# A change to a kernel

A Trainium2 kernel in raw Bass. Each change is traced through the code before it is run; then its result is given, and at the end why.

## The inputs

From the reference program:

~~~python
kernel_name = 'mk_gnn_resnorm_d1_gnn_r8_9e3543'
~~~

The reference program's inputs, by name, type and shape:

~~~text
x: float32 [384, 1024]
src: int32 [6144]
dst: int32 [6144]
edge_type_5: int32 [6144]
L0_gnn_edge_type_weights: float32 [4]
L0_gnn_wq: float32 [1024, 1024]
L0_gnn_bq: float32 [1024]
L0_gnn_wk: float32 [1024, 1024]
L0_gnn_bk: float32 [1024]
L0_gnn_wv: float32 [1024, 1024]
L0_gnn_bv: float32 [1024]
L0_gnn_wiq: float32 [1024, 1024]
L0_gnn_biq: float32 [1024]
L0_gnn_wik: float32 [1024, 1024]
L0_gnn_bik: float32 [1024]
L0_gnn_wiv: float32 [1024, 1024]
L0_gnn_biv: float32 [1024]
L0_gnn_wo: float32 [1024, 1024]
L0_gnn_bo: float32 [1024]
~~~

## The kernel

This version passes the check below. Parts that the changes do not touch are left out, as marked.

~~~python
from contextlib import ExitStack
import concourse.bass as bass
import numpy as np
from concourse import mybir
F32 = mybir.dt.float32
F32R = mybir.dt.float32r
BF16 = mybir.dt.bfloat16
FP16 = mybir.dt.float16
I32 = mybir.dt.int32
ACT = mybir.ActivationFunctionType
ALU = mybir.AluOpType
AX_X = mybir.AxisListType.X
ds = bass.ds
P = 128
N = 384
NT = N // P
F = 1024
KT = F // P
HEADS = 16
D = F // HEADS
PAIRS = HEADS // 2
HALF = 512
ETYPES = 4
LN_EPS = 1e-5
E = 6144
CHUNKS = E // P
GC = 8
GROUPS = CHUNKS // GC
GE = GC * P
WC = 4
WINDOWS = CHUNKS // WC
BEYOND = float(1 << 18)
RING = 4
L1_TILES = 3 * KT
IV_TILE = L1_TILES
PAIR_TILE = IV_TILE + KT
WO_TILE = PAIR_TILE + 2 * PAIRS
TILES = WO_TILE + KT
LAST_TILES = TILES - RING
SCORE_PLACES = (3, 4, 5)
TRANSPOSES_FROM, VALUES_FROM = 2, 5
LEAD = 2
FIRST_COLS = 448
SHARED_TILES = 2
WARM_UP = 16
HALVES = (slice(0, HALF), slice(HALF, F))
V2_PIECES = [[(2 * n + h, HALVES[h]) for h in range(2)] for n in range(NT)]
OUT_PIECES = [[(6, HALVES[0]), (7, HALVES[1])], [(0, HALVES[0]), (1, HALVES[1])],
              [(2, HALVES[0]), (3, slice(HALF, F - HALF // 2)), (4, slice(F - HALF // 2, F))]]
NEG = -3.0e38
SCALE = 1.0 / 8.0
def pool_cols(t):
    return slice(HALF, HALF + HALF // 2) if t else slice(0, FIRST_COLS)
def gnn_layer(nc, x_t, x_rows, weights, bias_cols, bias_rows, edge_weights, edge_cols, edge_rows,
              key_rows, mask_cells, out):
    with ExitStack() as ctx:
        def sb(name, shape, dt):
            return ctx.enter_context(nc.sbuf_tensor(name, shape, dt))
        def sem(name):
            return ctx.enter_context(nc.semaphore(name))
        x_hi, x_lo = sb("x_hi", [P, KT, N], F32R), sb("x_lo", [P, KT, N], F32R)
        att_hi, att_lo = x_hi, x_lo
        h_hi, h_lo = sb("h_hi", [P, L1_TILES, N], F32R), sb("h_lo", [P, L1_TILES, N], F32R)
# ... lines 64 to 67 left out
        w_raw = sb("w_raw", [P, RING, F], F32)
        w_hi, w_lo = sb("w_hi", [P, RING, F], F32R), sb("w_lo", [P, RING, F], F32R)
        v2 = sb("v2", [P, NT, F], F32)
        vp = sb("vp", [P, 2, NT, 6 * D], F32R)
        EVEN_HIGH, EVEN_LOW, ODD_LOW, ODD_HIGH, ZERO, ODD_AGAIN = range(6)
# ... lines 73 to 84 left out
        h_hi_flat, h_lo_flat = (h[:, :, :].rearrange("p b n -> p (b n)") for h in (h_hi, h_lo))
        def w_part(t, s, cols):
            if isinstance(t, int) and t >= LAST_TILES:
                place = slice((t - LAST_TILES) * F + cols.start, (t - LAST_TILES) * F + cols.stop)
                return h_hi_flat[:, place], h_lo_flat[:, place]
            return w_hi[:, s, cols], w_lo[:, s, cols]
        def x_raw(k):
            return v2_flat[:, N * k:N * (k + 1)]
        keyb = probs[:, :, :].rearrange("p a b -> p (a b)")[:, 0:2 * GE].rearrange("p (s e) -> p s e", s=2)
# ... lines 94 to 97 left out
        ec = sb("ec", [P, 3, CHUNKS], I32)
        er = sb("er", [CHUNKS, 2, P], I32)
# ... lines 100 to 104 left out
        ew, ew_abs, ew_exp, ew_ln, ew_pos, soft = (
            sb(n, [P, ETYPES], F32) for n in ("ew", "ew_abs", "ew_exp", "ew_ln", "ew_pos", "soft"))
        zeros = sb("zeros", [P, P], F32)
        att_half, att_sum = (sb(n, [P, N], F32)[:, :] for n in ("att_half", "att_sum"))
        bank = [ctx.enter_context(nc.psum_tensor(f"bank{i}", [P, HALF], F32)) for i in range(8)]
        acc = bank[6:8]
        score_bank = [bank[i] for i in (0, 1, 2, 3, 0, 1)]
        def pt_bank(a, g):
            if isinstance(a, int) and a == PAIRS - 1:
                return bank[(2, 3)[g % 2]]
            return bank[(0, 2, 3)[g % 3]]
        out_bank = [bank[i] for i in (4, 5)]
        def v_pair(a):
            return v2[:, :, ds(a * P, P)].rearrange("p n (h d) -> p n h d", h=2)
        def v_slots(par, first, last):
            step = last - first
            return vp[:, par, :, :].rearrange("p n (z d) -> p n z d", z=6)[:, :, first:last + 1:step, :]
        raw_loaded = [sem(f"raw_loaded{s}") for s in range(RING)]
        x_loaded = [sem(f"x_loaded{s}") for s in range(KT)]
        small_loaded = sem("small_loaded")
        edges_loaded = sem("edges_loaded")
# ... lines 126 to 130 left out
        rows_loaded = sem("rows_loaded")
        res_loaded = sem("res_loaded")
        biv_loaded, bo_loaded = sem("biv_loaded"), sem("bo_loaded")
        x_hi_done, x_lo_done = sem("x_hi_done"), sem("x_lo_done")
        w_hi_done, w_lo_dve, w_lo_pool = sem("w_hi_done"), sem("w_lo_dve"), sem("w_lo_pool")
        q_doubled = sem("q_doubled")
        first_half_hi, first_half_lo = sem("first_half_hi"), sem("first_half_lo")
        tile_done = sem("tile_done")
        acc_hi = sem("acc_hi")
        acc_free = sem("acc_free")
        consts = sem("consts")
        consts_dve = sem("consts_dve")
        edge_prep = sem("edge_prep")
# ... lines 144 to 162 left out
        def _(sp):
            def first_tile(s):
                sp.dma_start(w_raw[:, s, :], weights[s, :, :]).then_inc(raw_loaded[s], 16)
            def load_tile(t, s):
                sp.wait_ge(w_hi_done, t - RING + 1)
                if t - RING >= PAIR_TILE:
                    sp.wait_ge(w_lo_pool, t - RING + 1 - PAIR_TILE + SHARED_TILES)
                else:
                    sp.wait_ge(w_lo_dve, t - RING + 1)
                    if t < RING + SHARED_TILES:
                        sp.wait_ge(w_lo_pool, t - RING + 1)
                sp.dma_start(w_raw[:, s, :], weights[ds(t, 1), :, :].rearrange("a p n -> (a p) n"))\
                  .then_inc(raw_loaded[s], 16)
            def load_rows(g, slot):
                sp.dma_start(keyb[:, slot, :], key_rows[ds(g, 1), :].to_broadcast([P, GE]))\
                  .then_inc(rows_loaded, 16)
            first_tile(0)
            for k in range(KT):
                sp.dma_start(x_raw(k), x_t[:, k, :]).then_inc(x_loaded[k], 16)
            first_tile(1)
            sp.dma_start(bcol[:, :], bias_cols).then_inc(small_loaded, 16)
            sp.wait_ge(edge_prep, 1)
            sp.dma_start(key_rows.rearrange("g (c e) -> (g c) e", e=P), er_key[:, :]).then_inc(scratch_stored, 16)
            first_tile(2)
            sp.wait_ge(scratch_stored, 16)
            load_rows(0, 0)
            first_tile(3)
            for s in range(RING):
                load_tile(RING + s, s)
            load_rows(1, 1)
            sp.wait_ge(table_made, 1)
            sp.dma_start(mask_cells.rearrange("(t p n) a -> p t (n a)", t=NT, p=P), mask[:, :, :])\
              .then_inc(table_filled, 16)
            for t in range(2 * RING, TILES):
                load_tile(t, t % RING)
                g, s = divmod(t, RING)
                if s == 1 and g < GROUPS:
                    sp.wait_ge(rows_loaded, 16 * g)
                    sp.wait_ge(cells_ready, g - 1)
                    load_rows(g, g % 2)
                if t == IV_TILE + RING + LEAD:
                    sp.wait_ge(cells_ready, GROUPS)
                    sp.dma_start(res[:, :, :], x_rows).then_inc(res_loaded, 16)
                    sp.dma_start(bo_row, bias_rows[1:2, :].to_broadcast([P, F])).then_inc(bo_loaded, 16)
                if t == RING * GROUPS - 1:
                    sp.dma_start(row[:, :], bias_rows[0:1, :].to_broadcast([P, F])).then_inc(biv_loaded, 16)
            for n in range(NT):
                for h, half in enumerate(HALVES):
                    if n < NT - 1:
                        sp.wait_ge(out_act, 2 * n + h + 1)
                    else:
                        sp.wait_ge((out_dve, out_act)[h], (1, 2 * n + 1)[h])
                    sp.dma_start(out[n * P:(n + 1) * P, half], res[:, n, half]).then_inc(stored, 16)
            sp.wait_ge(stored, 16 * 2 * NT)
        @block.gpsimd
        def _(pool):
# ... lines 219 to 221 left out
            nc.gpsimd.affine_select(out=later[:, :], in_=later[:, :], compare_op=ALU.is_gt, fill=0.0, base=0,
                                    pattern=[[1, WC * P]], channel_multiplier=-1).then_inc(consts, 1)
            nc.gpsimd.affine_select(out=ident[:, :], in_=ident[:, :], compare_op=ALU.not_equal, fill=1.0, base=0,
                                    pattern=[[1, P]], channel_multiplier=-1).then_inc(consts, 1)
            def low_part(t, s):
                pool.wait_ge(w_hi_done, t + 1)
                cols = pool_cols(t) if isinstance(t, int) and t < SHARED_TILES else slice(0, F)
                hi, lo = w_part(t, s, cols)
                nc.gpsimd.tensor_tensor(lo, w_raw[:, s, cols], hi.bitcast(F32), ALU.subtract)\
                    .then_inc(w_lo_pool, 1)
            def v_low(a, par):
                pool.wait_ge(vp_hi_done, a + 1)
                highs, lows = v_slots(par, EVEN_HIGH, ODD_HIGH), v_slots(par, EVEN_LOW, ODD_LOW)
                for n in range(NT):
                    nc.gpsimd.tensor_tensor(lows[:, n, :, :], v_pair(a)[:, n, :, :],
                                            highs[:, n, :, :].bitcast(F32), ALU.subtract)
                nc.gpsimd.tensor_copy(v_slots(par, ODD_AGAIN - 1, ODD_AGAIN)[:, :, 1, :],
                                      highs[:, :, 1, :].bitcast(F32)).then_inc(vp_done, 1)
            def att_low(a):
                pool.wait_ge(att_hi_done, a + 1)
                nc.gpsimd.tensor_tensor(att_lo[:, ds(a, 1), :].rearrange("p a n -> p (a n)"), att_sum,
                                        att_hi[:, ds(a, 1), :].rearrange("p a n -> p (a n)").bitcast(F32),
                                        ALU.subtract).then_inc(att_lo_done, 1)
            for t in range(SHARED_TILES):
                low_part(t, t)
            pool.wait_ge(table_filled, 16)
            pool.wait_ge(values_ready, 1)
            for w in range(WINDOWS):
                if w % (GC // WC) == 0:
                    pool.wait_ge(cells_ready, w // (GC // WC) + 1)
                if w:
# ... lines 253 to 267 left out
            def step(j, par):
                t = PAIR_TILE + 2 * j
                s0 = (2 * par + LEAD) % RING
                if not (isinstance(j, int) and j == 0):
                    v_low(j - 1, 1 - par)
                    pool.wait_ge(probs_ready, 2 * NT * j)
                low_part(t + LEAD, s0)
                if not (isinstance(j, int) and j < 2):
                    att_low(j - 2)
                low_part(t + LEAD + 1, s0 + 1)
# ... lines 278 to 287 left out
                    att_low(PAIRS - 2)
                if i == RING - 1:
                    att_low(PAIRS - 1)
                low_part(LAST_TILES + i, i)
        @block.scalar
        def _(act):
            act.dma_start(er[:, :, :], edge_rows).then_inc(edges_loaded, 16)
            act.dma_start(ec[:, :, :], edge_cols).then_inc(edges_loaded, 16)
            act.dma_start(ew[:, :], edge_weights.to_broadcast([P, ETYPES])).then_inc(small_loaded, 16)
            act.wait_ge(consts_dve, 1)
            nc.scalar.activation(std[:, 0:1], zeros[:, 0:1], ACT.Copy)
            def high_part(t, s, raws):
                act.wait_ge(raw_loaded[s], 16 * raws)
                nc.scalar.activation(w_part(t, s, slice(0, F))[0], w_raw[:, s, :], ACT.Copy).then_inc(w_hi_done, 1)
            def split(t, s, raws):
                act.wait_ge(tile_done, t - RING + 1)
                high_part(t, s, raws)
            high_part(0, 0, 1)
            for k in range(KT):
                act.wait_ge(x_loaded[k], 16)
                nc.scalar.activation(x_hi[:, k, :], x_raw(k), ACT.Copy).then_inc(x_hi_done, 1)
            act.wait_ge(raw_loaded[1], 16)
            for half, done in zip(HALVES, (first_half_hi, w_hi_done)):
                nc.scalar.activation(w_hi[:, 1, half], w_raw[:, 1, half], ACT.Copy).then_inc(done, 1)
            act.wait_ge(small_loaded, 32)
            nc.scalar.activation(ew_abs[:, :], ew[:, :], ACT.Abs).then_inc(act_step, 1)
            act.wait_ge(act_step, 1)
            nc.scalar.activation(ew_exp[:, :], ew_abs[:, :], ACT.Exp, scale=-1.0).then_inc(act_step, 1)
            act.wait_ge(act_step, 2)
            nc.scalar.activation(ew_ln[:, :], ew_exp[:, :], ACT.Ln, bias=1.0).then_inc(softplus_ln, 1)
            def group(g, first=False):
                for s in range(RING):
                    t = RING * g + s
                    late = first and s < LEAD
                    if not late:
                        high_part(t + LEAD, (s + LEAD) % RING, g + 1 + (s + LEAD) // RING)
                    act.wait_ge(tile_done, t + 1)
                    nc.scalar.activation(h_hi[:, ds(t, 1), :].rearrange("p a n -> p (a n)"), acc[s % 2][:, 0:N],
                                         ACT.Identity, bias=bcol[:, ds(t, 1)]).then_inc(acc_hi, 1)
                    if late:
                        high_part(t + LEAD, s + LEAD, 1)
            group(0, first=True)
            with act.Fori(1, GROUPS) as g:
                group(g)
            for t in range(IV_TILE, PAIR_TILE):
                split(t + LEAD, (t + LEAD) % RING, (t + LEAD) // RING + 1)
            def evacuate(t, u, slot, which):
                act.wait_ge(tile_done, t + 1)
                for h in range(2):
                    here = slice(h * D, (h + 1) * D)
                    ins = nc.scalar.activation((q_high, k_parts)[which][here, 2 * slot + h, :],
                                               acc[which][here, 0:N], ACT.Identity, bias=bcol[here, ds(u, 1)])
                ins.then_inc(acc_hi, 1)
            def double(par, h):
                here, there = slice(h * D, (h + 1) * D), slice((1 - h) * D, (2 - h) * D)
                nc.scalar.activation(q_high[there, 2 * par + h, :], q_high[here, 2 * par + h, :].bitcast(F32),
                                     ACT.Copy).then_inc(q_doubled, 1)
            def att_half_out(a, h):
                pe_groups = 2 * NT * a + (NT + NT * h)
                act.wait_ge(pv_done, pe_groups)
                here, there = slice(h * D, (h + 1) * D), slice((1 - h) * D, (2 - h) * D)
                nc.scalar.activation(att_half[here, :], out_bank[h][there, 0:N], ACT.Copy).then_inc(half_done, 1)
            def att_high(a):
                act.wait_ge(sum_done, 2 * a + 2)
                nc.scalar.activation(att_hi[:, ds(a, 1), :].rearrange("p a n -> p (a n)"), att_sum,
                                     ACT.Copy).then_inc(att_hi_done, 1)
            def v_high(a, par):
                nc.scalar.activation(v_slots(par, EVEN_HIGH, ODD_HIGH), v_pair(a), ACT.Copy).then_inc(vp_hi_done, 1)
            def exps(a, tiles=range(2 * NT)):
                for i in tiles:
                    act.wait_ge(masked, 2 * NT * a + (i + 1))
                    nc.scalar.activation(probs[:, i, :], probs[:, i, :], ACT.Exp, bias=neg_max[:, i:i + 1],
                                         scale=-1.0, accum_out=row_sum[:, i:i + 1]).then_inc(exp_done, 1)
            def pt_high(a, groups):
                for g in groups:
                    act.wait_ge(pt_ready, 2 * NT * a + (g + 1))
                    if g >= NT:
                        act.wait_ge(pv_done, 2 * NT * a + (g - NT + 1))
                    nc.scalar.activation(pt_hi[:, g % 3, :], pt_bank(a, g)[:, 0:N], ACT.Copy)\
                        .then_inc(pt_hi_done, 1)
            def step(j, par, first=0):
                t = PAIR_TILE + 2 * j
                a = j - 1
# ... lines 371 to 374 left out
                if attend:
                    if isinstance(j, int) and a == 0:
                        act.wait_ge(v2_ready, 2 * NT)
                    v_high(a, 1 - par)
                    if isinstance(j, int) and j < 2:
# ... lines 380 to 385 left out
                evacuate(t, L1_TILES + 2 * j, par, 0)
                act.wait_ge(acc_hi, L1_TILES + 1 + 2 * j)
                for h in range(2):
                    if attend:
# ... lines 390 to 410 left out
            exps(a, range(3, 6))
            act.wait_ge(tile_done, WO_TILE)
            for i in range(RING):
                if i == 1:
# ... lines 415 to 425 left out
            for n in range(NT):
                act.wait_ge(var_ready, n + 1)
                nc.scalar.activation(std[:, n:n + 1], mean_var[:, n, 1:2], ACT.Sqrt, bias=LN_EPS)\
                    .then_inc(std_ready, 1)
                act.wait_ge(rstd_ready, n + 1)
                for half in HALVES if n < NT - 1 else HALVES[1:]:
                    nc.scalar.activation(res[:, n, half], res[:, n, half], ACT.Identity, bias=shift[:, n:n + 1],
                                         scale=rstd[:, n:n + 1]).then_inc(out_act, 1)
        @block.vector
        def _(dve):
            steps = [0, 0]
            def then_settle(ins):
                steps[1] += 1
                ins.then_inc(dve_step, 1)
                dve.wait_ge(dve_step, steps[0] + steps[1])
            def new_part(before):
                steps[0], steps[1] = before, 0
            nc.vector.memset(zeros[:, :], 0.0).then_inc(consts_dve, 1)
            nc.vector.memset(vp[:, :, :, ZERO * D:(ZERO + 1) * D].bitcast(F32), 0.0).then_inc(acc_free, 2)
            nc.vector.memset(mask[:, :, :], NEG)
            dve.wait_ge(edges_loaded, 32)
            nc.vector.scalar_tensor_tensor(out=er_key[:, :], in0=er[:, 0, :], scalar=float(N), in1=er[:, 1, :],
                                           op0=ALU.mult, op1=ALU.add).then_inc(edge_prep, 1)
            def low_part(t, s):
                dve.wait_ge(w_hi_done, t + 1)
                cols = slice(pool_cols(t).stop, F) if isinstance(t, int) and t < SHARED_TILES else slice(0, F)
                hi, lo = w_part(t, s, cols)
                nc.vector.tensor_tensor(lo, w_raw[:, s, cols], hi.bitcast(F32), ALU.subtract)\
                    .then_inc(w_lo_dve, 1)
            low_part(0, 0)
            for k in range(KT):
                dve.wait_ge(x_hi_done, k + 1)
                nc.vector.tensor_tensor(x_lo[:, k, :], x_raw(k), x_hi[:, k, :].bitcast(F32),
                                        ALU.subtract).then_inc(x_lo_done, 1)
            half = HALVES[0]
            dve.wait_ge(first_half_hi, 1)
            nc.vector.tensor_tensor(w_lo[:, 1, half], w_raw[:, 1, half], w_hi[:, 1, half].bitcast(F32),
                                    ALU.subtract).then_inc(first_half_lo, 1)
            low_part(1, 1)
            dve.wait_ge(consts, 2)
            then_settle(nc.vector.scalar_tensor_tensor(out=key[:, :], in0=ec[:, 0, :], scalar=float(N),
                                                       in1=ec[:, 1, :], op0=ALU.mult, op1=ALU.add))
            def value_table():
                then_settle(nc.vector.tensor_scalar(ew_pos[:, :], ew[:, :], 0.0, None, ALU.max))
                dve.wait_ge(softplus_ln, 1)
                then_settle(nc.vector.tensor_tensor(soft[:, :], ew_ln[:, :], ew_pos[:, :], ALU.add))
                then_settle(nc.vector.tensor_scalar(soft[:, :], soft[:, :], 1.0 / SCALE, None, ALU.mult))
                for t in range(NT):
                    block_t = mask[:, t, t * P:(t + 1) * P]
                    ins = nc.vector.tensor_scalar(block_t, ident[:, :], 0.0, NEG, ALU.is_equal, ALU.mult)
                then_settle(ins)
                for t in range(NT):
                    block_t = mask[:, t, t * P:(t + 1) * P]
                    ins = nc.vector.scalar_tensor_tensor(out=block_t, in0=ident[:, :],
                                                         scalar=soft[:, ETYPES - 1:ETYPES], in1=block_t,
                                                         op0=ALU.mult, op1=ALU.add)
                ins.then_inc(table_made, 1)
                for c in range(ETYPES + 1):
                    w = (c - 1) % ETYPES
                    ins = nc.vector.tensor_scalar(one_value[:, c, :], ec[:, 2, :], float(c), soft[:, w:w + 1],
                                                  ALU.is_equal, ALU.mult)
                then_settle(ins)
                nc.vector.reduce_sum(cell_value[:, :], one_value[:, :, :].rearrange("p v c -> p c v"), axis=AX_X)\
                    .then_inc(values_ready, 1)
            def count_later(g, slot, chunks):
                for c in chunks:
                    n = P * (WC - c % WC)
                    nc.vector.scalar_tensor_tensor(
                        out=unread[:, c, 0:n],
                        in0=keyb[:, slot, P * c:P * c + n].rearrange("p a e -> p (a e)"),
                        scalar=key[:, ds(GC * g + c, 1)], in1=later[:, 0:n],
                        op0=ALU.is_equal, op1=ALU.mult, accum_out=n_later[:, ds(GC * g + c, 1)]).then_inc(dve_step, 1)
                    steps[1] += 1
            def choose_cells(g):
                mine = ds(GC * g, GC)
                dve.wait_ge(dve_step, steps[0] + steps[1])
                nc.vector.scalar_tensor_tensor(out=cell[:, mine], in0=n_later[:, mine], scalar=BEYOND,
                                               in1=key[:, mine], op0=ALU.mult, op1=ALU.add)\
                    .then_inc(cells_ready, 1)
            def evacuate(t, s):
                dve.wait_ge(acc_hi, t + 1)
                nc.vector.scalar_tensor_tensor(
                    out=h_lo[:, ds(t, 1), :].rearrange("p a n -> p (a n)"), in0=acc[s % 2][:, 0:N],
                    scalar=bcol[:, ds(t, 1)],
                    in1=h_hi[:, ds(t, 1), :].rearrange("p a n -> p (a n)").bitcast(F32),
                    op0=ALU.add, op1=ALU.subtract).then_inc(acc_free, 1)
            dve.wait_ge(small_loaded, 32)
            def group(g, slot, first=False):
                t = RING * g
                for s in range(RING):
                    low_part(t + LEAD + s, (LEAD + s) % RING)
                    if s == 0:
                        dve.wait_ge(rows_loaded, 16 * g + 16)
                    if not first:
                        count_later(g, slot, range(2 * s, 2 * s + 1))
                    evacuate(t + s, s)
                    if first and s == 1:
                        value_table()
                    count_later(g, slot, range(2 * s, 2 * s + 2) if first else range(2 * s + 1, 2 * s + 2))
                choose_cells(g)
            group(0, ds(0, 1), first=True)
            before = steps[1]
            STEPS_PER_GROUP = GC
            with dve.Fori(1, GROUPS) as g:
# ... lines 530 to 533 left out
            def lows(t):
                low_part(t + LEAD, (t + LEAD) % RING)
            for t in range(IV_TILE, PAIR_TILE - LEAD):
                lows(t)
            dve.wait_ge(biv_loaded, 16)
            for n in range(NT):
                for h in range(2):
                    if 2 * n + h < 5:
                        dve.wait_ge(v2_acc, 2 * n + h + 1)
                    else:
                        dve.wait_ge(tile_done, PAIR_TILE)
                    nc.vector.tensor_tensor(v2[:, n, h * HALF:(h + 1) * HALF], bank[2 * n + h][:, :],
                                            row[:, h * HALF:(h + 1) * HALF], ALU.add).then_inc(v2_ready, 1)
            def evacuate_pair(u, slot, which):
                dve.wait_ge(acc_hi, u + 1)
                for h in range(2):
                    here, there = slice(h * D, (h + 1) * D), slice((1 - h) * D, (2 - h) * D)
                    low = k_parts[there, 2 * slot + h, :] if which else q_low[slot][here, :]
                    ins = nc.vector.scalar_tensor_tensor(
                        out=low, in0=acc[which][here, 0:N], scalar=bcol[here, ds(u, 1)],
                        in1=(q_high, k_parts)[which][here, 2 * slot + h, :].bitcast(F32),
                        op0=ALU.add, op1=ALU.subtract)
                ins.then_inc(acc_free, 1)
            def add_halves(a, h):
                dve.wait_ge(half_done, 2 * a + (h + 1))
                if h == 0 and not (isinstance(a, int) and a == 0):
                    dve.wait_ge(att_lo_done, a)
                here = slice(h * D, (h + 1) * D)
                nc.vector.tensor_tensor(att_sum[here, :], out_bank[h][here, 0:N], att_half[here, :], ALU.add)\
                    .then_inc(sum_done, 1)
            def mask_scores(a, i):
                dve.wait_ge(scores_ready, 2 * NT * a + (i + 1))
                dve.sem_inc(scores_seen, 1)
                nc.vector.tensor_tensor_reduce(out=probs[:, i, :], in0=score_bank[i][:, 0:N], in1=mask[:, i // 2, :],
                                               scale=-SCALE, scalar=3.0e38, op0=ALU.add, op1=ALU.min,
                                               accum_out=neg_max[:, i:i + 1]).then_inc(masked, 1)
            def normalise(a, tiles):
                dve.wait_ge(exp_done, 2 * NT * a + (tiles[-1] + 1))
                cols = slice(tiles[0], tiles[-1] + 1, 2)
                then_settle(nc.vector.reciprocal(row_inv[:, cols], row_sum[:, cols]))
                for i in tiles:
                    nc.vector.tensor_scalar(probs[:, i, :], probs[:, i, :], row_inv[:, i:i + 1], None,
                                            ALU.mult).then_inc(probs_ready, 1)
            def pt_low(a, groups):
                for g in groups:
                    dve.wait_ge(pt_hi_done, 2 * NT * a + (g + 1))
                    nc.vector.tensor_tensor(pt_lo[:, g % 3, :], pt_bank(a, g)[:, 0:N],
                                            pt_hi[:, g % 3, :].bitcast(F32), ALU.subtract)\
                        .then_inc(pt_lo_done, 1)
# ... lines 583 to 616 left out
            SOFTMAX_STEPS = 4
# ... lines 618 to 632 left out
            for n in range(NT):
                for i, (b, cols) in enumerate(OUT_PIECES[n]):
                    part = res[:, n, cols]
                    dve.wait_ge(y_ready, 2 * n + i + 1)
                    then_settle(nc.vector.tensor_tensor(part, bank[b][:, 0:cols.stop - cols.start], part, ALU.add))
                    ins = nc.vector.bn_stats(stats[:, n, 6 * i:6 * i + 6], part)
                then_settle(ins)
                nc.vector.bn_aggr(mean_var[:, n, :], stats[:, n, 0:6 * i + 6]).then_inc(var_ready, 1)
                dve.wait_ge(std_ready, n + 1)
                then_settle(nc.vector.reciprocal(rstd[:, n:n + 1], std[:, n:n + 1]))
                nc.vector.scalar_tensor_tensor(out=shift[:, n:n + 1], in0=mean_var[:, n, 0:1], scalar=-1.0,
# ... lines 644 to 646 left out
            nc.vector.tensor_scalar(left, left, mean_var[:, n, 0:1], rstd[:, n:n + 1],
                                    ALU.subtract, ALU.mult).then_inc(out_dve, 1)
        @block.tensor
        def _(pe):
            def tile_ready(t, pair_tile=False):
                if pair_tile:
                    pe.wait_ge(w_lo_pool, t + 1 - PAIR_TILE + SHARED_TILES)
                else:
                    pe.wait_ge(w_lo_dve, t + 1)
                    if isinstance(t, int) and t < SHARED_TILES:
                        pe.wait_ge(w_lo_pool, t + 1)
            def by_outputs(out_ps, s, k, moving_hi, moving_lo):
                cols = slice(k * P, (k + 1) * P)
                pe.matmul(out_ps, w_hi[:, s, cols], moving_hi, start=(k == 0), stop=False)
                pe.matmul(out_ps, w_hi[:, s, cols], moving_lo, start=False, stop=False)
                return pe.matmul(out_ps, w_lo[:, s, cols], moving_hi, start=False, stop=(k == KT - 1))
            def by_nodes(pieces, t, left_hi, left_lo, start, stop):
                last = []
                for i, (left, which) in enumerate(((left_hi, 0), (left_hi, 1), (left_lo, 0))):
                    for b, cols in pieces:
                        ins = pe.matmul(bank[b][:, 0:cols.stop - cols.start], left,
                                        w_part(t, t % RING, cols)[which],
                                        start=(start and i == 0), stop=(stop and i == 2))
                        if i == 2:
                            last.append(ins)
                return last
            pe.wait_ge(consts_dve, 1)
            for i in range(WARM_UP):
                pe.matmul(acc[0][:, 0:P], zeros[:, :], zeros[:, :], start=True, stop=True)
            def group(g, first=False):
                for s in range(RING):
                    t = RING * g + s
                    by_halves = first and s == 1
                    if by_halves:
                        pe.wait_ge(first_half_lo, 1)
                    else:
                        tile_ready(t)
                    pe.wait_ge(acc_free, t + 1)
                    for k in range(KT):
                        if first and s == 0:
                            pe.wait_ge(x_lo_done, k + 1)
                        if by_halves and k == KT // 2:
                            tile_ready(t)
                        ins = by_outputs(acc[s % 2][:, 0:N], s, k, x_hi[:, k, :], x_lo[:, k, :])
                    ins.then_inc(tile_done, 1)
            group(0, first=True)
            with pe.Fori(1, GROUPS) as g:
                group(g)
            for k in range(KT):
                t = IV_TILE + k
                tile_ready(t)
                if k == 0:
# ... lines 699 to 701 left out
                for n in range(NT):
# ... lines 703 to 705 left out
                    if k == KT - 1:
                        last[0].then_inc(v2_acc, 1)
                        if n < NT - 1:
                            last[1].then_inc(v2_acc, 1)
                last[1].then_inc(tile_done, 1)
            def scores(a, par, b):
                q = slice(b * P, (b + 1) * P)
# ... lines 713 to 719 left out
                for h in range(2):
                    here = slice(h * D, (h + 1) * D)
                    pe.matmul(score_bank[2 * b + h][:, 0:N], q_low[par][here, q], k_parts[here, 2 * par + h, :],
                              start=False, stop=True).then_inc(scores_ready, 1)
            def transposes(a, g):
                h, m = divmod(g, NT)
                pe.wait_ge(probs_ready, 2 * NT * a + NT * (h + 1))
                for b in range(NT):
                    ins = pe.transpose(pt_bank(a, g)[:, b * P:(b + 1) * P],
                                       probs[:, 2 * b + h, m * P:(m + 1) * P], ident[:, :])
                ins.then_inc(pt_ready, 1)
            def values(a, par, g):
                h, m = divmod(g, NT)
# ... lines 733 to 736 left out
                pe.wait_ge(pt_lo_done, 2 * NT * a + (g + 1))
                def product(slots, pt, start=False, stop=False):
                    rows = D * len(slots)
                    return pe.matmul(out_bank[h][0:rows, 0:N], vp[:, par, m, slots.start * D:slots.stop * D],
                                     pt[:, g % 3, :], start=start, stop=stop)
# ... lines 742 to 746 left out
                else:
                    product(high, pt_lo)
                    ins = product(both, pt_hi, stop=True)
                ins.then_inc(pv_done, 1)
            def step(j, par):
                start = isinstance(j, int) and j < 1
# ... lines 753 to 784 left out
            def project(n, k, pieces=slice(None)):
                if n == 0:
                    tile_ready(WO_TILE + k, pair_tile=True)
                    pe.wait_ge(att_lo_done, k + 1)
                cols = slice(n * P, (n + 1) * P)
                return by_nodes(OUT_PIECES[n][pieces], WO_TILE + k, att_hi[:, k, cols], att_lo[:, k, cols],
                                k == 0, k == KT - 1)
# ... lines 792 to 838 left out
_OUT = (N, F)
def kernel(x, src, dst, edge_type_5, L0_gnn_edge_type_weights, L0_gnn_wq, L0_gnn_bq, L0_gnn_wk, L0_gnn_bk,
# ... lines 841 to 844 left out
    def by_out(w):
        return np.asarray(w).reshape(KT, P, KT, P).transpose(0, 3, 2, 1).reshape(KT, P, F)
    def by_in(w):
        return np.asarray(w).T.reshape(KT, P, F)
    x = np.asarray(x)
    pairs = np.stack([by_out(L0_gnn_wiq), by_out(L0_gnn_wik)], axis=1).reshape(2 * PAIRS, P, F)
    weights = np.concatenate([by_out(L0_gnn_wq), by_out(L0_gnn_wk), by_out(L0_gnn_wv), by_in(L0_gnn_wiv), pairs,
                              by_in(L0_gnn_wo)])
# ... lines 853 to 868 left out
    args = [nc.dram_tensor(n, v.shape, mybir.dt.from_np(v.dtype), kind="ExternalInput").ap()
            for n, v in arrays.items()]
    key_rows = nc.dram_tensor("key_rows", (GROUPS, GE), F32, kind="Internal").ap()
    mask_cells = nc.dram_tensor("mask_cells", (N * N, 1), F32, kind="Internal").ap()
    out = nc.dram_tensor("out", _OUT, F32, kind="ExternalOutput").ap()
# ... lines 874 to 877 left out
~~~

## The check

Each version is built for the chip and then run in the instruction-level simulator with its race detector on. The run must end, and the outputs must be finite and agree with the reference within bounds. A version can fail by a data race, a semaphore race, a deadlock, NaN or inf, wrong values, a read of memory that it has not written, or a refusal by the build. The simulator fills memory that was never written with NaN and refuses most reads of bytes that still belong to an earlier tile. The race detector takes semaphore waits and drains, with what follows from them, as order. Queue order serves between TensorE's matmuls and transposes, except in the row-tile case below; on another engine it does not order a compute instruction's write after an earlier compute instruction's read, whatever the distance. It also counts as data races, when nothing orders them, two engines on one PSUM bank and 32-partition quadrant, reads included; two matmuls from different row tiles of one tiling mode into one bank and quadrant; and two Pool instructions in which different Q7 cores both read or both write the same 16 partitions, the cores being counted from each operand's start partition. A wait on an engine's compute instruction covers its earlier compute instructions. Most reads of SBUF or PSUM bytes last written under another tensor's name are refused, padding included.

## Change 1, to the kernel above

~~~diff
--- before.py
+++ after.py
@@ -40,8 +40,7 @@
 SCORE_PLACES = (3, 4, 5)
 TRANSPOSES_FROM, VALUES_FROM = 2, 5
 LEAD = 2
-FIRST_COLS = 448
-SHARED_TILES = 2
+FIRST_TILES = 2
 WARM_UP = 16
 HALVES = (slice(0, HALF), slice(HALF, F))
 V2_PIECES = [[(2 * n + h, HALVES[h]) for h in range(2)] for n in range(NT)]
@@ -49,8 +48,6 @@
               [(2, HALVES[0]), (3, slice(HALF, F - HALF // 2)), (4, slice(F - HALF // 2, F))]]
 NEG = -3.0e38
 SCALE = 1.0 / 8.0
-def pool_cols(t):
-    return slice(HALF, HALF + HALF // 2) if t else slice(0, FIRST_COLS)
 def gnn_layer(nc, x_t, x_rows, weights, bias_cols, bias_rows, edge_weights, edge_cols, edge_rows,
               key_rows, mask_cells, out):
     with ExitStack() as ctx:
@@ -108,6 +105,7 @@
         att_half, att_sum = (sb(n, [P, N], F32)[:, :] for n in ("att_half", "att_sum"))
         bank = [ctx.enter_context(nc.psum_tensor(f"bank{i}", [P, HALF], F32)) for i in range(8)]
         acc = bank[6:8]
+        first_acc = bank[4:6]
         score_bank = [bank[i] for i in (0, 1, 2, 3, 0, 1)]
         def pt_bank(a, g):
             if isinstance(a, int) and a == PAIRS - 1:
@@ -134,6 +132,7 @@
         x_hi_done, x_lo_done = sem("x_hi_done"), sem("x_lo_done")
         w_hi_done, w_lo_dve, w_lo_pool = sem("w_hi_done"), sem("w_lo_dve"), sem("w_lo_pool")
         q_doubled = sem("q_doubled")
+        first_half_loaded = [sem(f"first_half_loaded{t}") for t in range(FIRST_TILES)]
         first_half_hi, first_half_lo = sem("first_half_hi"), sem("first_half_lo")
         tile_done = sem("tile_done")
         acc_hi = sem("acc_hi")
@@ -166,27 +165,36 @@
             def load_tile(t, s):
                 sp.wait_ge(w_hi_done, t - RING + 1)
                 if t - RING >= PAIR_TILE:
-                    sp.wait_ge(w_lo_pool, t - RING + 1 - PAIR_TILE + SHARED_TILES)
+                    sp.wait_ge(w_lo_pool, t - RING + 1 - PAIR_TILE)
                 else:
                     sp.wait_ge(w_lo_dve, t - RING + 1)
-                    if t < RING + SHARED_TILES:
-                        sp.wait_ge(w_lo_pool, t - RING + 1)
                 sp.dma_start(w_raw[:, s, :], weights[ds(t, 1), :, :].rearrange("a p n -> (a p) n"))\
                   .then_inc(raw_loaded[s], 16)
             def load_rows(g, slot):
                 sp.dma_start(keyb[:, slot, :], key_rows[ds(g, 1), :].to_broadcast([P, GE]))\
                   .then_inc(rows_loaded, 16)
-            first_tile(0)
-            for k in range(KT):
+            def half_tile(t, h):
+                sp.dma_start(w_raw[:, t, HALVES[h]], weights[t, :, HALVES[h]])\
+                  .then_inc((first_half_loaded, raw_loaded)[h][t], 16)
+            def x_block(k):
                 sp.dma_start(x_raw(k), x_t[:, k, :]).then_inc(x_loaded[k], 16)
-            first_tile(1)
+            half_tile(0, 0)
+            x_block(1)
+            x_block(2)
+            half_tile(0, 1)
+            half_tile(1, 1)
+            for k in range(4, KT):
+                x_block(k)
+            sp.dma_start(er[:, :, :], edge_rows).then_inc(edges_loaded, 16)
+            first_tile(2)
+            sp.dma_start(ec[:, :, :], edge_cols).then_inc(edges_loaded, 16)
+            sp.dma_start(ew[:, :], edge_weights.to_broadcast([P, ETYPES])).then_inc(small_loaded, 16)
             sp.dma_start(bcol[:, :], bias_cols).then_inc(small_loaded, 16)
+            first_tile(3)
             sp.wait_ge(edge_prep, 1)
             sp.dma_start(key_rows.rearrange("g (c e) -> (g c) e", e=P), er_key[:, :]).then_inc(scratch_stored, 16)
-            first_tile(2)
             sp.wait_ge(scratch_stored, 16)
             load_rows(0, 0)
-            first_tile(3)
             for s in range(RING):
                 load_tile(RING + s, s)
             load_rows(1, 1)
@@ -225,7 +233,7 @@
                                     pattern=[[1, P]], channel_multiplier=-1).then_inc(consts, 1)
             def low_part(t, s):
                 pool.wait_ge(w_hi_done, t + 1)
-                cols = pool_cols(t) if isinstance(t, int) and t < SHARED_TILES else slice(0, F)
+                cols = slice(0, F)
                 hi, lo = w_part(t, s, cols)
                 nc.gpsimd.tensor_tensor(lo, w_raw[:, s, cols], hi.bitcast(F32), ALU.subtract)\
                     .then_inc(w_lo_pool, 1)
@@ -242,8 +250,6 @@
                 nc.gpsimd.tensor_tensor(att_lo[:, ds(a, 1), :].rearrange("p a n -> p (a n)"), att_sum,
                                         att_hi[:, ds(a, 1), :].rearrange("p a n -> p (a n)").bitcast(F32),
                                         ALU.subtract).then_inc(att_lo_done, 1)
-            for t in range(SHARED_TILES):
-                low_part(t, t)
             pool.wait_ge(table_filled, 16)
             pool.wait_ge(values_ready, 1)
             for w in range(WINDOWS):
@@ -291,9 +297,9 @@
                 low_part(LAST_TILES + i, i)
         @block.scalar
         def _(act):
-            act.dma_start(er[:, :, :], edge_rows).then_inc(edges_loaded, 16)
-            act.dma_start(ec[:, :, :], edge_cols).then_inc(edges_loaded, 16)
-            act.dma_start(ew[:, :], edge_weights.to_broadcast([P, ETYPES])).then_inc(small_loaded, 16)
+            act.dma_start(x_raw(0), x_t[:, 0, :]).then_inc(x_loaded[0], 16)
+            act.dma_start(w_raw[:, 1, HALVES[0]], weights[1, :, HALVES[0]]).then_inc(first_half_loaded[1], 16)
+            act.dma_start(x_raw(3), x_t[:, 3, :]).then_inc(x_loaded[3], 16)
             act.wait_ge(consts_dve, 1)
             nc.scalar.activation(std[:, 0:1], zeros[:, 0:1], ACT.Copy)
             def high_part(t, s, raws):
@@ -302,13 +308,23 @@
             def split(t, s, raws):
                 act.wait_ge(tile_done, t - RING + 1)
                 high_part(t, s, raws)
-            high_part(0, 0, 1)
-            for k in range(KT):
+            def first_high(t, h):
+                act.wait_ge((first_half_loaded, raw_loaded)[h][t], 16)
+                nc.scalar.activation(w_hi[:, t, HALVES[h]], w_raw[:, t, HALVES[h]], ACT.Copy)\
+                    .then_inc((first_half_hi, w_hi_done)[h], 1)
+            def x_high(k):
                 act.wait_ge(x_loaded[k], 16)
                 nc.scalar.activation(x_hi[:, k, :], x_raw(k), ACT.Copy).then_inc(x_hi_done, 1)
-            act.wait_ge(raw_loaded[1], 16)
-            for half, done in zip(HALVES, (first_half_hi, w_hi_done)):
-                nc.scalar.activation(w_hi[:, 1, half], w_raw[:, 1, half], ACT.Copy).then_inc(done, 1)
+            first_high(0, 0)
+            x_high(0)
+            first_high(1, 0)
+            for k in range(1, 4):
+                x_high(k)
+            first_high(0, 1)
+            first_high(1, 1)
+            for k in range(4, KT):
+                x_high(k)
+            high_part(2, 2, 1)
             act.wait_ge(small_loaded, 32)
             nc.scalar.activation(ew_abs[:, :], ew[:, :], ACT.Abs).then_inc(act_step, 1)
             act.wait_ge(act_step, 1)
@@ -318,14 +334,12 @@
             def group(g, first=False):
                 for s in range(RING):
                     t = RING * g + s
-                    late = first and s < LEAD
-                    if not late:
+                    if not (first and s == 0):
                         high_part(t + LEAD, (s + LEAD) % RING, g + 1 + (s + LEAD) // RING)
                     act.wait_ge(tile_done, t + 1)
-                    nc.scalar.activation(h_hi[:, ds(t, 1), :].rearrange("p a n -> p (a n)"), acc[s % 2][:, 0:N],
+                    ps = first_acc[s] if first and s < FIRST_TILES else acc[s % 2]
+                    nc.scalar.activation(h_hi[:, ds(t, 1), :].rearrange("p a n -> p (a n)"), ps[:, 0:N],
                                          ACT.Identity, bias=bcol[:, ds(t, 1)]).then_inc(acc_hi, 1)
-                    if late:
-                        high_part(t + LEAD, s + LEAD, 1)
             group(0, first=True)
             with act.Fori(1, GROUPS) as g:
                 group(g)
@@ -443,25 +457,33 @@
             nc.vector.memset(zeros[:, :], 0.0).then_inc(consts_dve, 1)
             nc.vector.memset(vp[:, :, :, ZERO * D:(ZERO + 1) * D].bitcast(F32), 0.0).then_inc(acc_free, 2)
             nc.vector.memset(mask[:, :, :], NEG)
+            def low_part(t, s):
+                dve.wait_ge(w_hi_done, t + 1)
+                cols = slice(0, F)
+                hi, lo = w_part(t, s, cols)
+                nc.vector.tensor_tensor(lo, w_raw[:, s, cols], hi.bitcast(F32), ALU.subtract)\
+                    .then_inc(w_lo_dve, 1)
+            def first_low(t, h):
+                dve.wait_ge((first_half_hi, w_hi_done)[h], t + 1)
+                nc.vector.tensor_tensor(w_lo[:, t, HALVES[h]], w_raw[:, t, HALVES[h]],
+                                        w_hi[:, t, HALVES[h]].bitcast(F32), ALU.subtract)\
+                    .then_inc((first_half_lo, w_lo_dve)[h], 1)
+            def x_low(k):
+                dve.wait_ge(x_hi_done, k + 1)
+                nc.vector.tensor_tensor(x_lo[:, k, :], x_raw(k), x_hi[:, k, :].bitcast(F32),
+                                        ALU.subtract).then_inc(x_lo_done, 1)
+            first_low(0, 0)
+            x_low(0)
+            first_low(1, 0)
+            for k in range(1, 4):
+                x_low(k)
+            first_low(0, 1)
+            first_low(1, 1)
+            for k in range(4, KT):
+                x_low(k)
             dve.wait_ge(edges_loaded, 32)
             nc.vector.scalar_tensor_tensor(out=er_key[:, :], in0=er[:, 0, :], scalar=float(N), in1=er[:, 1, :],
                                            op0=ALU.mult, op1=ALU.add).then_inc(edge_prep, 1)
-            def low_part(t, s):
-                dve.wait_ge(w_hi_done, t + 1)
-                cols = slice(pool_cols(t).stop, F) if isinstance(t, int) and t < SHARED_TILES else slice(0, F)
-                hi, lo = w_part(t, s, cols)
-                nc.vector.tensor_tensor(lo, w_raw[:, s, cols], hi.bitcast(F32), ALU.subtract)\
-                    .then_inc(w_lo_dve, 1)
-            low_part(0, 0)
-            for k in range(KT):
-                dve.wait_ge(x_hi_done, k + 1)
-                nc.vector.tensor_tensor(x_lo[:, k, :], x_raw(k), x_hi[:, k, :].bitcast(F32),
-                                        ALU.subtract).then_inc(x_lo_done, 1)
-            half = HALVES[0]
-            dve.wait_ge(first_half_hi, 1)
-            nc.vector.tensor_tensor(w_lo[:, 1, half], w_raw[:, 1, half], w_hi[:, 1, half].bitcast(F32),
-                                    ALU.subtract).then_inc(first_half_lo, 1)
-            low_part(1, 1)
             dve.wait_ge(consts, 2)
             then_settle(nc.vector.scalar_tensor_tensor(out=key[:, :], in0=ec[:, 0, :], scalar=float(N),
                                                        in1=ec[:, 1, :], op0=ALU.mult, op1=ALU.add))
@@ -502,10 +524,10 @@
                 nc.vector.scalar_tensor_tensor(out=cell[:, mine], in0=n_later[:, mine], scalar=BEYOND,
                                                in1=key[:, mine], op0=ALU.mult, op1=ALU.add)\
                     .then_inc(cells_ready, 1)
-            def evacuate(t, s):
+            def evacuate(t, ps):
                 dve.wait_ge(acc_hi, t + 1)
                 nc.vector.scalar_tensor_tensor(
-                    out=h_lo[:, ds(t, 1), :].rearrange("p a n -> p (a n)"), in0=acc[s % 2][:, 0:N],
+                    out=h_lo[:, ds(t, 1), :].rearrange("p a n -> p (a n)"), in0=ps[:, 0:N],
                     scalar=bcol[:, ds(t, 1)],
                     in1=h_hi[:, ds(t, 1), :].rearrange("p a n -> p (a n)").bitcast(F32),
                     op0=ALU.add, op1=ALU.subtract).then_inc(acc_free, 1)
@@ -514,13 +536,19 @@
                 t = RING * g
                 for s in range(RING):
                     low_part(t + LEAD + s, (LEAD + s) % RING)
+                    if first and s < FIRST_TILES:
+                        evacuate(t + s, first_acc[s])
+                        if s < FIRST_TILES - 1:
+                            continue
+                        value_table()
+                        dve.wait_ge(rows_loaded, 16)
+                        count_later(g, slot, range(2 * FIRST_TILES))
+                        continue
                     if s == 0:
                         dve.wait_ge(rows_loaded, 16 * g + 16)
                     if not first:
                         count_later(g, slot, range(2 * s, 2 * s + 1))
-                    evacuate(t + s, s)
-                    if first and s == 1:
-                        value_table()
+                    evacuate(t + s, acc[s % 2])
                     count_later(g, slot, range(2 * s, 2 * s + 2) if first else range(2 * s + 1, 2 * s + 2))
                 choose_cells(g)
             group(0, ds(0, 1), first=True)
@@ -650,11 +678,9 @@
         def _(pe):
             def tile_ready(t, pair_tile=False):
                 if pair_tile:
-                    pe.wait_ge(w_lo_pool, t + 1 - PAIR_TILE + SHARED_TILES)
+                    pe.wait_ge(w_lo_pool, t + 1 - PAIR_TILE)
                 else:
                     pe.wait_ge(w_lo_dve, t + 1)
-                    if isinstance(t, int) and t < SHARED_TILES:
-                        pe.wait_ge(w_lo_pool, t + 1)
             def by_outputs(out_ps, s, k, moving_hi, moving_lo):
                 cols = slice(k * P, (k + 1) * P)
                 pe.matmul(out_ps, w_hi[:, s, cols], moving_hi, start=(k == 0), stop=False)
@@ -673,23 +699,25 @@
             pe.wait_ge(consts_dve, 1)
             for i in range(WARM_UP):
                 pe.matmul(acc[0][:, 0:P], zeros[:, :], zeros[:, :], start=True, stop=True)
-            def group(g, first=False):
-                for s in range(RING):
+            for k in range(KT):
+                pe.wait_ge(x_lo_done, k + 1)
+                for t in range(FIRST_TILES):
+                    if k == 0:
+                        pe.wait_ge(first_half_lo, t + 1)
+                    if k == KT // 2:
+                        tile_ready(t)
+                    ins = by_outputs(first_acc[t][:, 0:N], t, k, x_hi[:, k, :], x_lo[:, k, :])
+                    if k == KT - 1:
+                        ins.then_inc(tile_done, 1)
+            def group(g, slots=range(RING)):
+                for s in slots:
                     t = RING * g + s
-                    by_halves = first and s == 1
-                    if by_halves:
-                        pe.wait_ge(first_half_lo, 1)
-                    else:
-                        tile_ready(t)
+                    tile_ready(t)
                     pe.wait_ge(acc_free, t + 1)
                     for k in range(KT):
-                        if first and s == 0:
-                            pe.wait_ge(x_lo_done, k + 1)
-                        if by_halves and k == KT // 2:
-                            tile_ready(t)
                         ins = by_outputs(acc[s % 2][:, 0:N], s, k, x_hi[:, k, :], x_lo[:, k, :])
                     ins.then_inc(tile_done, 1)
-            group(0, first=True)
+            group(0, range(FIRST_TILES, RING))
             with pe.Fori(1, GROUPS) as g:
                 group(g)
             for k in range(KT):
~~~

### Trace

1. The diff in order, without judgement.
 - Constants: `FIRST_COLS`, `SHARED_TILES` and `pool_cols` go; `FIRST_TILES = 2` comes.
 - `first_acc = bank[4:6]`, PSUM banks 4 and 5, for tiles 0 and 1.
 - Two new semaphores, `first_half_loaded[0..1]`.
 - SP: `load_tile` loses the `w_lo_pool` wait for early tiles and the offset of 2 for late ones. Tiles 0 and 1 load in halves. The er, ec and ew loads move to SP. `first_tile(2)` and `first_tile(3)` are issued before the `edge_prep` wait.
 - Pool: whole-width `low_part`; the two leading calls are gone.
 - ACT: three leading loads, `first_high`, `x_high`, an early `high_part(2, 2, 1)`, and first-tile evacuation from banks 4 and 5.
 - DVE: `first_low` and `x_low` precede the edge key; `group` has a new branch for s < 2, which moves the `rows_loaded` wait.
 - PE: tiles 0 and 1 interleaved by k into banks 4 and 5; `group(0, range(2, 4))`.

2. Do the split loads cover what is read? `first_half_loaded[0]` and `raw_loaded[0]` get 16 each from SP, as does `raw_loaded[1]`; ACT's queue gives `first_half_loaded[1]` 16. The x blocks 1, 2, 4..7 come from SP and 0, 3 from ACT, one semaphore each. `first_high(t, h)` waits on its own half's semaphore. `high_part(4, 0, 2)` waits `raw_loaded[0]` 32, met only after both the half load and `load_tile(4, 0)`. Complete.

3. Split counts. ACT: (0,0) and (1,0) give `first_half_hi` 1, 2; (0,1) and (1,1) give `w_hi_done` 1, 2; `high_part(2,2,1)` gives 3. Group 0: s=0 none, s=1 tile 3 (4), s=2 tile 4 (5), s=3 tile 5 (6). DVE: `first_half_lo` 1, 2, `w_lo_dve` 1, 2, then tiles 2, 3, 4, 5 give 3..6. PE at k=0 needs `first_half_lo` 1, then 2, and at k=4 `w_lo_dve` 1 and 2, where columns 512 onward begin. Every matmul's columns are written.

4. Is a ring slot overwritten too early? `load_tile(4, 0)` waits `w_hi_done` 1 and `w_lo_dve` 1. Each is given by the second half's instruction, whose wait covers the first half's on that engine. Pool no longer reads slots 0 and 1. `high_part(4, 0, 2)` overwrites `w_hi` slot 0 after ACT waited `tile_done` 2; the DVE readers are behind the raw load. No overlap.

5. PSUM. Warm-up uses bank 6, on PE itself. Tiles 0 and 1 are accumulation groups in separate banks 4 and 5, each started once at k=0, so neither clears the other's bits. ACT reads after `tile_done` t+1, DVE after `acc_hi` t+1. `acc_free` starts at 2; evacuations give 3, 4, ... Tile 2 waits 3, tile 3 waits 4, and the last loop tile 23 waits 24, so the banks 4 and 5 reads of tiles 0 and 1 are long covered before the V2 matmuls.

6. `w_lo_pool` now starts at 0. Pair tile PAIR_TILE waits 1, the next 2; `load_tile` for t-RING = PAIR_TILE waits 1. Pool's calls for PAIR_TILE and PAIR_TILE+1 lie in lines left out; the printed offsets all drop by 2 together with the two removed increments. Consistent as printed.

7. Is there a cycle? SP waits `edge_prep` only after issuing all x, edge, ew, bcol and tile 0..3 loads. DVE reaches `edge_prep` after `x_low(7)`, which needs only those loads and ACT. `value_table` needs `softplus_ln`, which ACT gives before its group 0. No cycle there.

8. `dve_step` count: group 0 counts chunks 0..3 at s=1, 4..5 at s=2, 6..7 at s=3, eight as before. `key` is settled first, and `choose_cells` waits for all. The chunk bookkeeping balances.

9. The moved `rows_loaded` wait. SP prints `load_rows(0, 0)`, then `load_tile(4..7)`, then `load_rows(1, 1)`, with no `rows_loaded` wait among them. Both row loads increment the same semaphore by 16. What kept the second from being in flight at DVE's wait for 16? Previously, DVE at s=0 did `low_part(2)` (`w_lo_dve` 3), then `wait_ge(rows_loaded, 16)`, and only at s=1 `low_part(3)` (the 4th). `load_tile(7, 3)` waits `w_lo_dve` 4, so `load_rows(1, 1)` came after DVE had passed the wait.

10. Now, s=0: `low_part(2)`, `evacuate(0)`, `continue`. s=1: `low_part(3)` gives `w_lo_dve` 4, then `evacuate(1)`, `value_table()`, and only then `dve.wait_ge(rows_loaded, 16)`. SP can pass `load_tile(7, 3)` as soon as `low_part(3)` ends and issue `load_rows(1, 1)` while DVE is still in the value table.

11. Does another wait close it? `load_tile(4..7)` need `w_hi_done` 1..4 and `w_lo_dve` 1..4. `w_hi_done` 4 is `high_part(3, 3, 1)`, behind `tile_done` 1; tiles 0 and 1 on PE need nothing from `rows_loaded`. `scratch_stored` 16 precedes both row loads. The `sp.wait_ge(rows_loaded, 16 * g)` with g=2 comes only in the later loop, after `load_rows(1, 1)`. Nothing orders the second load after completion of the first or after DVE's wait.

12. Does sharing SP's queue help? The Trainium skill's DMA page says completion is not FIFO per issuing engine, and that two in-flight DMAs sharing one semaphore can fill a wait before the earlier has fully landed. So 16 can be reached from load 1's increments, in part or in whole, while `count_later` reads `keyb` slot 0. That read is then also unordered with load 0's write, as a consequence of the ambiguous wait.

13. Remaining places. `small_loaded` and `edges_loaded` also have two loads each, but every waiter asks for 32, the full total.

14. Weighing: arithmetic, banks, ring slots and progress all hold. The fault is the DVE wait for `rows_loaded` 16, which increments of either row load can now meet. The missing order is structural and independent of timing, so a detector based on waits should report it. A data race on `keyb` slot 0 is the second possible name for it. The forecast is a semaphore race.

Verdict before the run: it fails with a semaphore race (chance of passing: 8 in 100).

### Result

The version failed with a semaphore race.

~~~text
SemaphoreRace: DVE (I-1188) waits for semaphore $121 rows_loaded >= 16, which can be met by SP (I-70) (incremented it to 16) and also by SP (I-83) (incremented it to 32): on hardware the wait may pass after either.
~~~

## Trying a fix

Steps 9 to 12 found it: I-1188 is DVE's wait for `rows_loaded` >= 16, I-70 is `load_rows(0, 0)` and I-83 is `load_rows(1, 1)`. The second increment must follow the first's completion; an SP wait before `load_rows(1, 1)` supplies that and keeps DVE's new order.

~~~diff
--- before.py
+++ after.py
@@ -198,4 +198,5 @@
             for s in range(RING):
                 load_tile(RING + s, s)
+            sp.wait_ge(rows_loaded, 16)
             load_rows(1, 1)
             sp.wait_ge(table_made, 1)
~~~

The second load's increments now come after the 16 that DVE's wait counts, so only the first load can meet it; the later loop already waits for `16 * g` in this way. The new SP wait depends only on `load_rows(0, 0)`, already issued, so it closes no cycle, and no count changes. The remaining risk is a second fault behind this one, possibly in lines left out, such as the reduced `w_lo_pool` counts. Chance of passing: 90 in 100.

The patched version passed the check.

The pass confirms that the added wait orders the two row loads and that no second fault showed behind them; the patched version was not run on a chip. It cures the fault and keeps the whole change, giving up only the overlap of those two loads. "The second increment must follow the first's completion" is too strict: following DVE's wait would also do. The doubt about `w_lo_pool` guessed at left-out lines.

## Why change 1 failed

The deciding rule, for a `>=` wait on a semaphore that only DMAs raise, by 16 each, as here: an increment that the wait does not count is safe only when it is ordered after the wait, or after the increments that the wait counted. The Trainium skill's DMA page adds that one issuing queue gives no FIFO completion. Before the change, `w_lo_dve` 4 came after DVE's wait and held back the second load. By that page a chip could let DVE read stale bytes of `keyb` slot 0, depending on timing.

The trace in hindsight. Steps 9 to 11 decided it. Recounted, they hold: `low_part` of tile 2 gives `w_lo_dve` 3, tile 3 gives 4, `load_tile(7, 3)` waits for 4, and in the failing version SP's first wait on `rows_loaded` is for 32, at t=9.

Step 6 rested partly on left-out Pool lines and said so; the patched version keeps that numbering and passed, which settles the doubt for the simulator. Step 12's unordered read of `keyb` slot 0 follows from the same wait, and the repair removes it too. Step 7 has one slip: SP does not issue all the x and tile 0 to 3 loads, since ACT issues x blocks 0 and 3 and the first half of tile 1. ACT does so before any wait of its own, so no cycle follows. The doubts on banks 4 and 5 and on ring slots closed as traced.

To carry over. When a wait on a semaphore shared by successive DMAs is moved later in an engine's stream, check whether an increment that now comes before it is what releases the next DMA on that semaphore. If so, and the DMAs go on sharing that semaphore and the wait does not ask for their full total, something such as another chain of waits must order the next DMA's increments after the moved wait, or after the first DMA's full count; a wait by the issuer on that count is one way.
